# A change to a kernel

A Trainium2 kernel in Tile for eight cores. Each change is traced through the code before it is run; then its result is given, and at the end why.

## The inputs

From the reference program:

~~~python
kernel_name = 'mk_conv_attn_hybrid_d2_conv_nchw512_r4_289ad9'
~~~

The reference program's inputs, by name, type and shape, before any split over the cores:

~~~text
x: bfloat16 [16, 128, 16, 16]
L0_conv_Wq: bfloat16 [16, 128]
L0_conv_bq: bfloat16 [16]
L0_conv_Wk: bfloat16 [16, 128]
L0_conv_bk: bfloat16 [16]
L0_conv_Wv: bfloat16 [128, 128]
L0_conv_bv: bfloat16 [128]
L0_conv_gamma: bfloat16 [1]
L1_attn_Wq: bfloat16 [128, 128]
L1_attn_Wk: bfloat16 [128, 128]
L1_attn_Wv: bfloat16 [128, 128]
L1_attn_Wo: bfloat16 [128, 128]
L1_ffn_router_w: bfloat16 [128, 8]
L1_ffn_router_b: bfloat16 [8]
L1_ffn_w1: bfloat16 [8, 128, 256]
L1_ffn_b1: bfloat16 [8, 256]
L1_ffn_wg: bfloat16 [8, 256, 256]
L1_ffn_bg: bfloat16 [8, 256]
L1_ffn_wv: bfloat16 [8, 256, 256]
L1_ffn_bv: bfloat16 [8, 256]
L1_ffn_w2: bfloat16 [8, 256, 128]
L1_ffn_b2: bfloat16 [8, 128]
~~~

## The kernel

This version passes the check below.

~~~python
import contextlib
import ml_dtypes
import numpy as np
from concourse.libnrt import PhysicalAddress, get_dma_mask_from_physical, logical_to_physical_core_id
from concourse import mybir
ORDER = """
pQ00:0 st1 rp:1 pK00:2 pK01:3 v0:4 K00@A pQ01:5 Q00@V ln1 kr00_3@G kr00_2@V kr00_1@V Q01@A ns S2:0 kr00_0@G
sc1 V0@A S1:1 K01@A S0:5 M1 S3:4 kr01_0@G fl1:3 F0:2 F1:2 kr01_1@G aT1@A M0 S4:2 kr01_2@G v1:3 pQ11:1 M3
kr01_3@G V1@A q200:5 Q11@A S6:3 M2 q2c00@A pK11:4 pQ10:1 E1:5 K11@A M6 q201:0 Q10@A S7:4 kr11_0@G X1 M4 E0:1
kr11_2@G S12:3 q2c01@A kr11_1@G M7 pK10:5 X0 S5:2 kr11_3@G E3:0 K10@A M5 E2:1 X3 PV0:4 kr10_3@G S13:5 M12
PV1:4 X2 kr10_0@G q210:2 PV3:4 kr10_1@G M13 S11:0 q2c10@A S8:1 kr10_2@G E6:2 M11 z PV2:4 E7:5 X6 S9:3 M8 E5:0
X7 PV6:4 S10:2 M9 X5 E4:1 PV7:4 M10 S15:5 X4 wc PV5:4 q230:0 M15 S14:3 q2c30@A PV4:4 q220:2 nrm0 E13:0 q2c20@A
E12:5 X13 M14 E11:2 nfl0:4 X12 E10:1 ot0@V E9:0 X11 add0 q231:5 xr0@V X9 PV12:4 E8:3 q2c31@V PV13:4 X10 raw0
fst0 PV9:4 E14:5 X8 PV10:4 E15:1 xf0@V pow0 PV11:4 PV8:4 dot0 X15 sca@V F2:3 X14 PV15:4 score0 F3:3 ms0 F4:3
xfl0:3 PV14:4 F5:5 xT0@A F6:5 nrm1 F7:5 exs0 GQ0:3 tl GQ2:5 G0 GQ7:4 GQ1:1 nfl1:0 g0:2 dg01 ot1@V SI0 gx0 add1
gt0:0 SI7 GQ3:3 dg03 gtc0@V VQ0:2 xr1@V SI1 VQ1:4 AC0 g1:0 SI2 dg02 GQ4:1 gx1@A fst1 W0 T0 SI3 g3:2 AC1 VQ2:0
pow1 hi1@A g2:5 gx3@A GQ6:3 lo1@V GQ5:4 gx2@A AC2 scb@G hl1:2 W1 SI6 xf1@V VQ6:5 SI5 VQ5:0 AC6 dot1 VQ4:3 vc5
VQ7:4 ms1 score1 SI4 xfl1:5 W6 AC5 W2 xT1@A AC4 VQ3:1 tanh GQ8:5 vc3 GQ15:0 G1 GQ12:3 SI8 GQ13:2 AC3 W5 SI15
GQ14:5 W4 SI13 AC7 GQ11:0 dg11 SI14 g4:1 W3 gx4 SI12 W7 GQ9:5 dg13 SI11 yo0 g5:4 VQ9:1 SI9 gx5@V GQ10:3 dg12
VQ8:0 SI10 AC9 g7:5 VQ10:4 gx7@A gt1:2 AC8 VQ11:3 g6:1 vc11 VQ14:5 gtc1@V AC10 VQ15:0 gx6@A W8 AC11 W9 AC15
vc14 T1 VQ12:1 VQ13:4 AC14 AC12 W11 W15 AC13 W10 W12 W14 W13 yo1
"""
AXES = ("core_a", "core_b", "hbm")
F32 = mybir.dt.float32
F16 = mybir.dt.float16
BF16 = mybir.dt.bfloat16
ACT = mybir.ActivationFunctionType
ALU = mybir.AluOpType
AX = mybir.AxisListType
def input_shard_spec():
    s = {"x": (AXES, None, None, None)}
    for n in ("w1", "wg", "wv"):
        s["L1_ffn_" + n] = (AXES, None, None)
    for n in ("b1", "bg", "bv"):
        s["L1_ffn_" + n] = (AXES, None)
    return s
def _constants():
    eye = np.eye(128, dtype=np.float32)
    idx = np.arange(128)
    blk = (idx[:, None] // 4 == idx[None, :] // 4).astype(np.float32) * 0.25
    small = np.zeros((128, 4), np.float32)
    small[:, 1] = 1e-5
    small[:, 2] = (idx % 32 == 16).astype(np.float32)
    small[:, 3] = -0.5
    c32 = np.concatenate([blk, small], axis=1)
    dT = eye.copy()
    dT[127, :] = -1.0
    dT[:, 127] = 0.0
    e127 = np.zeros((128, 128), np.float32)
    e127[0, 127] = 1.0
    cbf = np.concatenate([eye, dT, e127], axis=1).astype(ml_dtypes.bfloat16)
    return c32, cbf, eye.astype(np.float16), eye
def kernel(tc, ins, outs):
    nc = tc.nc
    out = outs[0]
    groups = [list(range(8))]
    c32d, cbfd, cfhd, cidd = (nc.inline_tensor(a, name=n) for a, n in zip(_constants(), ("c32d", "cbfd", "cfhd", "cidd")))
    ET = mybir.EngineType
    with (
        tc.manual_schedule(engines={ET.PE, ET.DVE, ET.Activation, ET.Pool}),
        tc.sbuf_pool(name="const", bufs=1) as cp,
        tc.sbuf_pool(name="work", bufs=1) as wp,
        tc.sbuf_pool(name="rot", bufs=3) as rp,
        tc.psum_pool(name="pr", bufs=2) as prp,
        tc.psum_pool(name="b0", bufs=1) as bp0,
        tc.psum_pool(name="b1", bufs=1) as bp1,
        tc.psum_pool(name="b2", bufs=1) as bp2,
        tc.psum_pool(name="b3", bufs=1) as bp3,
        tc.psum_pool(name="b4", bufs=1) as bp4,
        tc.psum_pool(name="b5", bufs=1) as bp5,
    ):
        def bank(pool, name):
            return lambda shape, dt=F32: pool.tile(shape, dt, name=name, tag=name)
        pr = bank(prp, "pr")
        banks = [bank(p, f"b{i}") for i, p in enumerate((bp0, bp1, bp2, bp3, bp4, bp5))]
        pl, pm = banks[0], banks[1]
        def pair(i):
            n = [0]
            def f(shape, dt=F32):
                n[0] += 1
                return banks[i + n[0] % 2](shape, dt)
            return f
        pe, ps = pair(2), pair(4)
        mm = nc.tensor.matmul
        x = cp.tile([128, 2, 256], BF16, name="x")
        c32 = cp.tile([128, 132], F32, name="c32")
        idf_ = cp.tile([128, 128], F32, name="idf")
        cbf = cp.tile([128, 3, 128], BF16, name="cbf")
        idh = cp.tile([128, 128], F16, name="idh")
        l0w = cp.tile([128, 2, 128], BF16, name="l0w")
        l0T = cp.tile([128, 2, 4, 32], BF16, name="l0T")
        lkT = cp.tile([128, 16], BF16, name="lkT")
        cols = cp.tile([128, 2], BF16, name="cols")
        bkb = cp.tile([128, 16], BF16, name="bkb")
        bvb = cp.tile([128, 128], BF16, name="bvb")
        brow = cp.tile([128, 768], BF16, name="brow")
        rbb = cp.tile([128, 8], BF16, name="rbb")
        aw = cp.tile([128, 4, 128], BF16, name="aw")
        w1 = cp.tile([128, 256], BF16, name="w1")
        wgv = cp.tile([128, 2, 2, 256], BF16, name="wgv")
        rw = cp.tile([128, 8], BF16, name="rw")
        b2 = cp.tile([128, 128], BF16, name="b2")
        w2 = cp.tile([128, 8, 2, 128], BF16, name="w2")
        B1, BG = 0, 256
        blk, idf = c32[:, 0:128], idf_[:]
        zeps, eps, kone, mhalf = c32[:, 128:130], c32[:, 129:130], c32[:, 130:131], c32[:, 131:132]
        idb, dT, e127 = cbf[:, 0], cbf[:, 1], cbf[:, 2]
        V_, A_, G_, T_ = nc.vector, nc.scalar, nc.gpsimd, nc.tensor
        kT = wp.tile([128, 4, 4, 32], F16, name="kT")
        wqk = cp.tile([128, 2, 8, 32], BF16, name="wqk")
        wvo = cp.tile([128, 2, 128], BF16, name="wvo")
        Kms = [wp.tile([128, 2, 4, 256], F16, name=f"Km{b}") for b in range(2)]
        V = wp.tile([128, 4, 8, 17], F16, name="V")
        nms = [[wp.tile([128, 2, 4, 32], F16, name=f"nm{b}{g}") for g in range(2)] for b in range(2)]
        gts = [wp.tile([128, 256], F16, name=f"gt{b}") for b in range(2)]
        colf = cp.tile([128, 2], F32, name="colf")
        rwf = wp.tile([128, 8], F32, name="rwf")
        ones = wp.tile([128, 128], BF16, name="ones")
        wz = wp.tile([128, 256], BF16, name="wz")
        def warm(n, tile=None):
            t = pl([128, 256]) if tile is None else tile
            for _ in range(n):
                mm(t[:, 0:256], wz[:, 0:128], wz[:], start=True, stop=True)
        A_.preload_act_table_set("natural_log_exp_and_others")
        nc.sync.dma_start(out=x[:], in_=ins["x"].rearrange("b c h w -> c b (h w)"))
        A_.dma_start(out=c32[:], in_=c32d[:, :])
        V_.memset(l0w[:, 1], 0.0)
        V_.memset(wz[:], 0.0)
        V_.memset(l0T[:, 1], 0.0)
        V_.memset(brow[:], 0.0)
        V_.memset(Kms[0][:], 0.0)
        G_.dma_start(out=l0w[32:48, 1, :], in_=ins["L0_conv_Wq"][:, :])
        G_.dma_start(out=l0w[0:16, 1, :], in_=ins["L0_conv_Wk"][:, :])
        nc.sync.dma_start(out=cbf[:], in_=cbfd[:, :].rearrange("p (a c) -> p a c", a=3))
        A_.dma_start(out=l0w[:, 0, :], in_=ins["L0_conv_Wv"][:, :])
        nc.sync.dma_start(out=idh[:], in_=cfhd[:, :])
        G_.memset(cols[:], 0.0)
        G_.dma_start(out=bkb[:], in_=ins["L0_conv_bk"][:].unsqueeze(0).to_broadcast([128, 16]))
        G_.dma_start(out=bvb[:], in_=ins["L0_conv_bv"][:].unsqueeze(0).to_broadcast([128, 128]))
        for r in (0, 32, 64):
            G_.dma_start(out=cols[r:r + 16, 0:1], in_=ins["L0_conv_bq"][:].unsqueeze(1))
        G_.dma_start(out=cols[:, 1:2], in_=ins["L0_conv_gamma"][:].unsqueeze(0).to_broadcast([128, 1]))
        for i, n in enumerate(("Wq", "Wk", "Wv", "Wo")):
            nc.sync.dma_start(out=aw[:, i, :], in_=ins["L1_attn_" + n][:, :])
        nc.sync.dma_start(out=w1[:], in_=ins["L1_ffn_w1"].rearrange("e c h -> c (e h)"))
        nc.sync.dma_start(out=brow[0:1, B1:B1 + 256], in_=ins["L1_ffn_b1"][:, :])
        nc.sync.dma_start(out=wgv[:, :, 0], in_=ins["L1_ffn_wg"].rearrange("e (k p) f -> p (e k) f", p=128))
        nc.sync.dma_start(out=wgv[:, :, 1], in_=ins["L1_ffn_wv"].rearrange("e (k p) f -> p (e k) f", p=128))
        nc.sync.dma_start(out=brow[0:1, BG:BG + 256], in_=ins["L1_ffn_bg"][:, :])
        nc.sync.dma_start(out=brow[0:1, BG + 256:BG + 512], in_=ins["L1_ffn_bv"][:, :])
        nc.sync.dma_start(out=rw[:], in_=ins["L1_ffn_router_w"][:, :])
        nc.sync.dma_start(out=rbb[:], in_=ins["L1_ffn_router_b"][:].unsqueeze(0).to_broadcast([128, 8]))
        nc.sync.dma_start(out=idf_[:], in_=cidd[:, :])
        nc.sync.dma_start(out=w2[:], in_=ins["L1_ffn_w2"].rearrange("e (k p) d -> p e k d", p=128))
        Rs = [pr([128, 4, 128]) for _ in range(2)]
        xt = x[:].rearrange("p b (t n) -> p (b t) n", n=128)
        xn = wp.tile([128, 2, 256], F16, name="xn")
        xlo = wp.tile([128, 2, 256], F16, name="xlo")
        x32 = wp.tile([128, 2, 256], F32, name="x32")
        xnt = xn[:].rearrange("p b (t n) -> p (b t) n", n=128)
        xlot = xlo[:].rearrange("p b (t n) -> p (b t) n", n=128)
        sts = [wp.tile([128, 6], F32, name=f"st{b}") for b in range(2)]
        mvs = [wp.tile([128, 2], F32, name=f"mv{b}") for b in range(2)]
        gss = [wp.tile([128, 3], F32, name=f"gs{b}") for b in range(2)]
        grss = [wp.tile([128, 1], F32, name=f"grs{b}") for b in range(2)]
        warm(12)
        for b in range(2):
            V_.bn_stats(sts[b][:], x[:, b])
        for b in range(2):
            V_.bn_aggr(mvs[b][:], sts[b][:])
        for b in range(2):
            V_.scalar_tensor_tensor(mvs[b][:, 1:2], mvs[b][:, 0:1], mvs[b][:, 0:1], mvs[b][:, 1:2], op0=ALU.mult, op1=ALU.add)
        for t in range(4):
            mm(Rs[t // 2][:, t % 2], xt[:, t], idb, start=(t % 2 == 0), stop=False, skip_group_check=True)
        warm_t = pl([128, 256])
        warm(1, warm_t)
        l0p = pe([128, 2, 128], BF16)
        gps = [pm([128, 2]), ps([128, 2])]
        mm(gps[0][:], blk, mvs[0][:], start=True, stop=True)
        for i in (1, 0):
            T_.transpose(l0p[:, i], l0w[:, i], idb)
        mm(gps[1][:], blk, mvs[1][:], start=True, stop=True)
        warm(4, warm_t)
        V_.memset(kT[:], 0.0)
        V_.memset(wqk[:], 0.0)
        lnvs = [wp.tile([128, 1], F32, name=f"glnv{b}") for b in range(2)]
        def gn_stats(b):
            V_.tensor_tensor(gss[b][:, 0:2], gps[b][:], zeps, op=ALU.add)
            V_.scalar_tensor_tensor(gss[b][:, 2:3], gss[b][:, 0:1], gss[b][:, 0:1], gss[b][:, 1:2], op0=ALU.mult, op1=ALU.subtract)
            A_.activation(lnvs[b][:], gss[b][:, 2:3], ACT.Ln, scale=-1.0)
            A_.activation(grss[b][:], lnvs[b][:], ACT.Exp, scale=-0.5)
        def gn_apply(eng, dst, b):
            eng.tensor_scalar(dst, x[:, b], gss[b][:, 0:1], grss[b][:, 0:1], op0=ALU.subtract, op1=ALU.mult)
        gn_stats(0)
        V_.tensor_copy(lkT[:], l0p[:, 1, 0:16])
        V_.tensor_copy(l0T[:, 1, 0:3, 0:16], l0p[:, 1, 32:48].unsqueeze(1).to_broadcast([128, 3, 16]))
        A_.copy(l0T[:, 0].rearrange("p r d -> p (r d)"), l0p[:, 0])
        gn_stats(1)
        gn_apply(V_, xn[:, 0], 0)
        gn_apply(V_, xn[:, 1], 1)
        gn_apply(G_, x32[:, 0], 0)
        G_.tensor_tensor(xlo[:, 0], x32[:, 0], xn[:, 0], op=ALU.subtract)
        G_.memset(V[:], 1.0)
        for g in range(2):
            G_.memset(nms[0][g][:], 0.0)
        G_.memset(ones[:], 1.0)
        G_.tensor_copy(rwf[:], rw[:])
        G_.memset(b2[:], 0.0)
        for g in range(2):
            G_.memset(nms[1][g][:], 0.0)
        for b in range(2):
            G_.memset(gts[b][:], 0.0)
        G_.memset(Kms[1][:], 0.0)
        nc.sync.dma_start(out=b2[0:8, :], in_=ins["L1_ffn_b2"][:, :])
        vT = wp.tile([128, 4, 128], F16, name="vT")
        q = wp.tile([128, 4, 128], F16, name="q")
        vkT = wp.tile([128, 2, 128], F16, name="vkT")
        qb = [q[:, 2 * b:2 * b + 2].rearrange("p a b -> p (a b)") for b in range(2)]
        tt = [range(2 * b, 2 * b + 2) for b in range(2)]
        kps, vps, qps, vkps = [], [], [], []
        def l0_kv(b):
            kp = pm([128, 2, 16])
            vp = ps([128, 2, 128])
            for t in tt[b]:
                mm(kp[:, t - 2 * b], xnt[:, t], lkT[:], start=True, stop=True)
            for t in tt[b]:
                mm(vp[:, t - 2 * b], xnt[:, t], l0T[:, 0].rearrange("p r d -> p (r d)"), start=True, stop=True)
            V_.tensor_tensor(
                kT[:, 2 * b:2 * b + 2, 0:3, 0:16],
                kp[:].unsqueeze(2).to_broadcast([128, 2, 3, 16]),
                bkb[:].unsqueeze(1).unsqueeze(1).to_broadcast([128, 2, 3, 16]), op=ALU.add)
            A_.copy(vT[:, 2 * b:2 * b + 2], vp[:])
        def l0_q(b):
            qp = pe([128, 256])
            mm(qp[:], l0T[:, 1].rearrange("p r d -> p (r d)"), xn[:, b], start=True, stop=True)
            A_.activation(qb[b], qp[:], ACT.Identity, bias=colf[:, 0:1])
            qps.append(qp)
        def l0_qlo(b):
            V_.scalar_tensor_tensor(qb[b][32:64], qps[b][32:64], colf[32:64, 0:1], qb[b][32:64], op0=ALU.add, op1=ALU.subtract)
        def l0_vk(b):
            vkp = ps([128, 128])
            for t in tt[b]:
                mm(vkp[:], kT[:, t].rearrange("p r d -> p (r d)"), bvb[:], start=(t == 2 * b), stop=False)
            for t in tt[b]:
                mm(vkp[:], kT[:, t].rearrange("p r d -> p (r d)"), vT[:, t], start=False, stop=(t == 2 * b + 1))
            vkps.append(vkp)
        def l0_vkT(b):
            V_.tensor_scalar(vkT[:, b], vkps[b][:], colf[:, 1:2], None, op0=ALU.mult)
            V_.scalar_tensor_tensor(vkT[64:96, b], vkps[b][64:96], colf[64:96, 1:2], vkT[64:96, b], op0=ALU.mult, op1=ALU.subtract)
        def l0_add(b, src, last=False):
            for t in tt[b]:
                mm(Rs[b][:, t % 2], src[:, t], vkT[:, b] if last else idh[:], start=False, stop=last, skip_group_check=True)
        l0_kv(0)
        A_.copy(colf[:], cols[:])
        l0_q(0)
        l0_kv(1)
        l0_vk(0)
        l0_vkT(0)
        l0_q(1)
        l0_add(0, xnt)
        l0_add(0, xlot)
        l0_qlo(0)
        l0_add(1, xnt)
        gn_apply(V_, x32[:, 1], 1)
        mp = pl([128, 2, 128])
        w1m = wp.tile([128, 2, 128], F16, name="w1m")
        wown = wp.tile([128, 512], BF16, name="wown")
        wall = wp.tile([128, 8, 512], BF16, name="wall")
        for k in range(2):
            mm(mp[:, k], brow[:, B1 + 128 * k:B1 + 128 * k + 128], e127, start=(k == 0), stop=False, skip_group_check=True)
            mm(mp[:, k], w1[:, 128 * k:128 * k + 128], dT, start=False, stop=(k == 1), skip_group_check=True)
        A_.copy(w1m[:], mp[:])
        awp = pm([128, 4, 128], BF16)
        for i in range(4):
            T_.transpose(awp[:, i], aw[:, i], idb)
        awv = awp[:].rearrange("p i (h d) -> p i h d", d=16)
        A_.mul(wqk[:, 0, :, 0:16], awv[:, 0], 0.25)
        A_.copy(wqk[:, 1, :, 0:16], awv[:, 1])
        A_.copy(wvo[:], awp[:, 2:4])
        l0_add(0, q, True)
        l0_vk(1)
        def stats(src, name):
            mvt = wp.tile([128, 2, 2], F32, name=f"{name}mv")
            bss = [wp.tile([128, 6], F32, name=f"{name}bs{i}") for i in range(2)]
            for i in range(2):
                V_.bn_stats(bss[i][:], src[:, i])
            for i in range(2):
                V_.bn_aggr(mvt[:, i], bss[i][:])
            return mvt
        def rstd(mvt, name, pw=False):
            rs = wp.tile([128, 2], F32, name=f"{name}rs")
            t = wp.tile([128, 2], F32, name=f"{name}ve")
            if pw:
                V_.tensor_scalar(t[:], mvt[:, :, 1], 1e-5, None, op0=ALU.add)
                G_.tensor_tensor(rs[:], t[:], mhalf.to_broadcast([128, 2]), op=ALU.pow)
            else:
                A_.activation(t[:], mvt[:, :, 1], ACT.Ln, bias=eps)
                A_.activation(rs[:], t[:], ACT.Exp, scale=-0.5)
            return rs
        def scale(src, mvt, rs, name):
            xl = wp.tile([128, 2, 128], F16, name=f"{name}xl")
            for i in range(2):
                V_.tensor_scalar(xl[:, i], src[:, i], mvt[:, i, 0:1], rs[:, i:i + 1], op0=ALU.subtract, op1=ALU.mult)
            return xl
        def flip(xl, pool, eng, name):
            tp = pool([128, 2, 128], F16)
            for i in range(2):
                T_.transpose(tp[:, i], xl[:, i], idh[:])
            a = wp.tile([128, 256], F16, name=name)
            (eng.copy if eng is A_ else eng.tensor_copy)(a[:], tp[:].rearrange("p t n -> p (t n)"))
            return a
        m0 = stats(Rs[0], "a0")
        r0 = rstd(m0, "a0")
        V_.tensor_tensor(xlo[:, 1], x32[:, 1], xn[:, 1], op=ALU.subtract)
        l0_qlo(1)
        fp = pl([128, 512])
        mm(fp[:], e127, brow[:, BG:BG + 512], start=True, stop=False)
        for k in range(2):
            mm(fp[:], w1m[:, k], wgv[:, k].rearrange("p a f -> p (a f)"), start=False, stop=(k == 1))
        A_.copy(wown[:], fp[:])
        with tc.collective(replica_groups=groups, shared_outs=[wall[:]], sems=1) as cc:
            (recv,) = cc.sems
            inc = cc.remote_dma_broadcast_einops(wall[:], wown[:], remote_sem=recv, repeat="R p f -> S p R f")
            cc.wait_inc(recv, inc, acquire=[wall[:]])
        l0_add(1, xlot)
        aa = []
        xl0 = scale(Rs[0], m0, r0, "a0")
        l0_vkT(1)
        aa.append(flip(xl0, pm, A_, "at0"))
        l0_add(1, q, True)
        POOL_PRODUCTS, Q2_PARTS, SPLIT = (3, 5, 11, 14), [[(0, 1), (2, 3)], [(0, 1, 2, 3)], [(0, 1, 2, 3)], [(0, 1), (2, 3)]], (0, 1)
        ENG = {"A": A_, "V": V_, "G": G_}
        on = [None]
        def copy(dst, src):
            eng = ENG[on[0] or "A"]
            (eng.copy if eng is A_ else eng.tensor_copy)(dst, src)
        def sb(shape, dt, name):
            return [wp.tile(shape, dt, name=f"{name}{b}") for b in range(2)]
        Qs, Ks = sb([128, 2, 256], F16, "Q"), sb([128, 2, 256], F16, "K")
        xrs, xfs = sb([128, 2, 128], F32, "xr"), sb([128, 2, 128], F32, "xf")
        xhs = sb([128, 2, 128], F16, "xh")
        scs, tops, exs, msks, ds = (sb([128, 2, 8], F32, n) for n in ("sc", "top", "ex", "msk", "d"))
        zs, Gs = sb([128, 2, 1], F32, "z"), sb([128, 2, 8], F16, "G")
        ves, rss = sb([128, 2], F32, "fve"), sb([128, 2], F32, "frs")
        dgs = sb([128, 4, 2, 2, 128], F16, "dg")
        xTs, ons, ots, yos = sb([128, 256], F16, "fT"), sb([128, 2, 8, 16], F16, "on"), sb([128, 2, 128], F16, "ot"), sb([128, 256], BF16, "yo")
        rls = sb([128, 2, 8, 1], F32, "rl")
        th, om = (wp.tile([128, 2, 8], F32, name=n) for n in ("th", "om"))
        rwc = wp.tile([128, 8], F32, name="rwc")
        rwp = wp.tile([128, 2, 8], F16, name="rwp")
        hls = sb([128, 2, 2, 128], F16, "hl")
        hlT = sb([128, 2, 2, 128], F16, "hlT")
        every = wp.tile([128, 8, 256], BF16, name="every")
        last = [wp.tile([128, 3 + h, 256], BF16, name=f"last{h}") for h in range(2)]
        ov = out.rearrange("(r b) c h w -> b c r (h w)", b=2)
        aa.append(wp.tile([128, 256], F16, name="at1"))
        P = {}
        fills, alloc = {}, list(banks)
        def taking(k):
            def f(*a):
                fills.pop(k, None)
                return alloc[k](*a)
            return f
        for k in range(6):
            banks[k] = taking(k)
        units = [(b, g, j) for b in range(2) for g in range(2) for j in range(4)]
        q2of, ln1, mts, ys, pts, xgs, sgs, acs, vcs, left = {}, {}, {}, {}, {}, {}, {}, {}, {}, {}
        def flat(t):
            return t.rearrange("p h d -> p (h d)")
        def project(n, k, w):
            b, g = int(n[2]), int(n[3])
            P[n] = banks[k]([128, 256])
            mm(P[n][:], flat(wqk[:, w, 4 * g:4 * g + 4]), aa[b][:], start=True, stop=True)
        def s_pK(n, k):
            project(n, k, 1)
        def s_pQ(n, k):
            project(n, k, 0)
        def s_K(n, k):
            b, g = int(n[1]), int(n[2])
            if on[0] == "V":
                V_.tensor_scalar(Ks[b][:, g], P["p" + n][:], kone, None, op0=ALU.add)
            else:
                A_.activation(Ks[b][:, g], P["p" + n][:], ACT.Identity, bias=kone)
        def s_Q(n, k):
            b, g = int(n[1]), int(n[2])
            copy(Qs[b][:, g], P["p" + n][:])
        def s_kr(n, k):
            b, g, j = int(n[2]), int(n[3]), int(n[5])
            ENG[on[0]].tensor_copy(Kms[b][32 * j:32 * j + 32, g, j], Ks[b][32 * j:32 * j + 32, g])
        def s_v(n, k):
            b = int(n[1])
            P[n] = banks[k]([128, 2, 8, 16])
            for i in range(2):
                mm(flat(P[n][:, i]), aa[b][:, 128 * i:128 * i + 128], wvo[:, 0], start=True, stop=True)
        def s_V(n, k):
            b = int(n[1])
            copy(V[:, 2 * b:2 * b + 2, :, 0:16].rearrange("p t h d -> p (t h) d"), P[f"v{b}"][:].rearrange("p t h d -> p (t h) d"))
        def s_rp(n, k):
            P[n] = banks[k]([128, 8])
            mm(P[n][:], ones[:], rw[:], start=True, stop=True)
        def s_ns(n, k):
            V_.scalar_tensor_tensor(rwc[:], P["rp"][:], -1.0 / 128, rwf[:], op0=ALU.mult, op1=ALU.add)
        def s_wc(n, k):
            G_.tensor_copy(rwp[:, 0], rwc[:])
            G_.tensor_tensor(rwp[:, 1], rwc[:], rwp[:, 0], op=ALU.subtract)
        def s_st(n, k):
            ln1["m"] = stats(Rs[1], "a1")
        def s_ln(n, k):
            ln1["r"] = rstd(ln1["m"], "a1")
        def s_sc(n, k):
            if n == "sc1":
                ln1["x"] = scale(Rs[1], ln1["m"], ln1["r"], "a1")
                return
            b = "ab".index(n[2])
            for i in range(2):
                ENG[on[0]].tensor_scalar(xhs[b][:, i], xrs[b][:, i], mts[b][:, i, 0:1], rss[b][:, i:i + 1], op0=ALU.subtract, op1=ALU.mult)
        def transposes(n, k, srcs, rows=128):
            P[n] = banks[k]([128, 2, 128], F16)
            for i in range(2):
                T_.transpose(P[n][0:rows, i], srcs[i], idh[:])
        def s_fl(n, k):
            transposes(n, k, [ln1["x"][:, i] for i in range(2)])
        def s_aT(n, k):
            copy(aa[1][:], flat(P["fl1"][:]))
        def s_q2(n, k):
            gi = int(n[2])
            b, g = divmod(gi, 2)
            P[n] = banks[k]([128, 256])
            mm(P[n][:], flat(wqk[:, 0, 4 * g:4 * g + 4]), aa[b][:], start=True, stop=False, skip_group_check=True)
            for qt in range(2):
                mm(P[n][:, 128 * qt:128 * qt + 128], flat(nms[b][g][:, qt]), idh[:], start=False, stop=(qt == 1), skip_group_check=True)
        def s_q2c(n, k):
            gi, part = int(n[3]), int(n[4])
            t = wp.tile([128, 256], F16, name="q2t" + n[3:])
            copy(t[:], P["q2" + n[3:]][:])
            for j in Q2_PARTS[gi][part]:
                q2of[4 * gi + j] = t
        def s_S(n, k):
            b, g, j = units[int(n[1:])]
            P[n] = banks[k]([128, 2, 256])
            for qt in range(2):
                mm(P[n][:, qt], Qs[b][:, g, 128 * qt:128 * qt + 128], Kms[b][:, g, j], start=True, stop=True)
        def s_M(n, k):
            b, g, j = units[int(n[1:])]
            V_.tensor_reduce(nms[b][g][:, :, j, 16], P["S" + n[1:]][:], axis=AX.X, op=ALU.max, negate=True)
        def s_E(n, k):
            u = int(n[1:])
            b, g, j = units[u]
            P[n] = banks[k]([128, 2, 256])
            for kt in range(2):
                mm(P[n][:, kt], Kms[b][:, g, j, 128 * kt:128 * kt + 128], q2of[u][:], start=True, stop=True)
        def s_X(n, k):
            u = int(n[1:])
            pts[u] = wp.tile([128, 2, 256], F16, name=f"pt{u}")
            A_.activation(pts[u][:], P[f"E{u}"][:], ACT.Exp)
        def s_PV(n, k):
            u = int(n[2:])
            b, g, j = units[u]
            h = 4 * g + j
            if f"ops{b}" not in P:
                P[f"ops{b}"] = banks[k]([128, 2, 8, 17])
            for qt in range(2):
                for kt in range(2):
                    mm(P[f"ops{b}"][:, qt, h], pts[u][:, kt, 128 * qt:128 * qt + 128], V[:, 2 * b + kt, h], start=(kt == 0), stop=(kt == 1))
        def s_nrm(n, k):
            b = int(n[3])
            o = P[f"ops{b}"]
            V_.reciprocal(rls[b][:], o[:, :, :, 16:17])
            V_.tensor_tensor(ons[b][:], o[:, :, :, 0:16], rls[b][:].to_broadcast([128, 2, 8, 16]), op=ALU.mult)
        def s_nfl(n, k):
            transposes(n, k, [flat(ons[int(n[3])][:, i]) for i in range(2)])
        def s_ot(n, k):
            b = int(n[2])
            copy(ots[b][:], P[f"nfl{b}"][:])
        def s_add(n, k):
            b = int(n[3])
            for qt in range(2):
                mm(Rs[b][:, qt], ots[b][:, qt], wvo[:, 1], start=False, stop=True, skip_group_check=True)
        def s_xr(n, k):
            b = int(n[2])
            copy(xrs[b][:], Rs[b][:, 0:2])
        def s_hi(n, k):
            b = int(n[2])
            copy(hls[b][:, 0], xrs[b][:])
        def s_lo(n, k):
            b = int(n[2])
            ENG[on[0]].tensor_tensor(hls[b][:, 1], xrs[b][:], hls[b][:, 0], op=ALU.subtract)
        def s_hl(n, k):
            b = int(n[2])
            P[n] = banks[k]([128, 2, 2, 128], F16)
            for h in range(2):
                for i in range(2):
                    T_.transpose(P[n][:, h, i], hls[b][:, h, i], idh[:])
        def s_raw(n, k):
            b = int(n[3])
            for i in range(2):
                T_.transpose(Rs[b][:, 2 + i], xrs[b][:, i], idf)
        def s_fst(n, k):
            b = int(n[3])
            mts[b] = stats(xrs[b], f"f{b}")
            if b == 1:
                V_.tensor_scalar(ves[b][:], mts[b][:, :, 1], 1e-5, None, op0=ALU.add)
        def s_pow(n, k):
            b = int(n[3])
            if b == 0:
                A_.activation(ves[b][:], mts[b][:, :, 1], ACT.Ln, bias=eps)
                A_.activation(rss[b][:], ves[b][:], ACT.Exp, scale=-0.5)
            else:
                G_.tensor_tensor(rss[b][:], ves[b][:], mhalf.to_broadcast([128, 2]), op=ALU.pow)
        def s_xf(n, k):
            b = int(n[2])
            if SPLIT[b]:
                copy(hlT[b][:], P[f"hl{b}"][:])
            else:
                copy(xfs[b][:], Rs[b][:, 2:4])
        def s_dot(n, k):
            b = int(n[3])
            for i in range(2):
                o = Rs[b][:, 0, 8 * i:8 * i + 8]
                if SPLIT[b]:
                    for j, (h, w) in enumerate(((0, 0), (1, 0), (0, 1))):
                        mm(o, hlT[b][:, h, i], rwp[:, w], start=(j == 0), stop=(j == 2), skip_group_check=True)
                else:
                    mm(o, xfs[b][:, i], rwc[:], start=True, stop=True)
        def s_ms(n, k):
            G_.memset(xhs[int(n[2])][:, :, 127:128], 1.0)
        def s_score(n, k):
            b = int(n[5])
            for i in range(2):
                V_.scalar_tensor_tensor(scs[b][:, i], Rs[b][:, 0, 8 * i:8 * i + 8], rss[b][:, i:i + 1], rbb[:], op0=ALU.mult, op1=ALU.add)
            for i in range(2):
                V_.max(tops[b][:, i], scs[b][:, i])
            V_.tensor_tensor(ds[b][:], scs[b][:], tops[b][:, :, 0:1].to_broadcast([128, 2, 8]), op=ALU.subtract)
            V_.tensor_tensor(msks[b][:], scs[b][:], tops[b][:, :, 1:2].to_broadcast([128, 2, 8]), op=ALU.is_ge)
        def s_exs(n, k):
            A_.activation(exs[0][:], ds[0][:], ACT.Exp)
        def s_tanh(n, k):
            A_.activation(th[:], ds[1][:], ACT.Tanh, scale=0.5)
        def s_G(n, k):
            b = int(n[1])
            if b == 1:
                V_.tensor_scalar(om[:], th[:], -1.0, 1.0, op0=ALU.mult, op1=ALU.add)
                V_.reciprocal(om[:], om[:])
                V_.scalar_tensor_tensor(exs[1][:], th[:], 1.0, om[:], op0=ALU.add, op1=ALU.mult)
            V_.reduce_sum(zs[b][:], exs[b][:], axis=AX.X)
            V_.reciprocal(zs[b][:], zs[b][:])
            for i in range(2):
                V_.scalar_tensor_tensor(Gs[b][:, i], exs[b][:, i], zs[b][:, i], msks[b][:, i], op0=ALU.mult, op1=ALU.mult)
        def s_dg(n, k):
            b, e2 = int(n[2]), int(n[3])
            G_.tensor_tensor(
                dgs[b][:, e2],
                idh[:].unsqueeze(1).unsqueeze(1).to_broadcast([128, 2, 2, 128]),
                Gs[b][:, :, 2 * e2:2 * e2 + 2].unsqueeze(3).to_broadcast([128, 2, 2, 128]),
                op=ALU.mult,
            )
        def s_xfl(n, k):
            transposes(n, k, [xhs[int(n[3])][:, i] for i in range(2)])
        def s_xT(n, k):
            b = int(n[2])
            copy(xTs[b][:], flat(P[f"xfl{b}"][:]))
        def s_gt(n, k):
            transposes(n, k, [Gs[int(n[2])][:, i] for i in range(2)], 8)
        def s_gtc(n, k):
            b = int(n[3])
            copy(gts[b][0:8, :], flat(P[f"gt{b}"][0:8]))
        def s_g(n, k):
            p = int(n[1])
            b, e2 = divmod(p, 4)
            gb = P[n] = banks[k]([128, 2, 2, 128])
            for t in range(2):
                if e2 == 0:
                    for i in range(2):
                        mm(gb[:, t, i], Gs[b][:, t, i:i + 1].to_broadcast([128, 128]), idh[:], start=True, stop=True)
                else:
                    mm(flat(gb[:, t]), xhs[b][:, t], flat(dgs[b][:, e2, t]), start=True, stop=True)
        def s_gx(n, k):
            p = int(n[2])
            b, e2 = divmod(p, 4)
            xgs[p] = wp.tile([128, 2, 2, 128], F16, name=f"xg{p}")
            xgv = xgs[p][:].rearrange("p e t n -> p t e n")
            if e2 == 0:
                V_.tensor_tensor(xgv, P[f"g{p}"][:], xTs[b][:].rearrange("p (t n) -> p t n", t=2).unsqueeze(2).to_broadcast([128, 2, 2, 128]), op=ALU.mult)
            else:
                copy(xgv, P[f"g{p}"][:])
        def s_GQ(n, k):
            b, i = divmod(int(n[2:]), 8)
            P[n] = banks[k]([128, 2, 256])
            for f in range(2):
                mm(P[n][:, f], wall[:, i, 128 * f:128 * f + 128], xTs[b][:], start=True, stop=True)
        def s_SI(n, k):
            e = int(n[2:])
            sgs[e] = wp.tile([128, 2, 256], BF16, name=f"sg{e}")
            A_.activation(sgs[e][:], P[f"GQ{e}"][:], ACT.Silu)
        def s_VQ(n, k):
            e = int(n[2:])
            P[n] = banks[k]([128, 2, 256])
            for f in range(2):
                mm(P[n][:, f], wall[:, e % 8, 256 + 128 * f:384 + 128 * f], xgs[e // 2][:, e % 2].rearrange("p t n -> p (t n)"), start=True, stop=True)
        def s_vc(n, k):
            e = int(n[2:])
            vcs[e] = wp.tile([128, 2, 256], BF16, name=f"vc{e}")
            A_.copy(vcs[e][:], P[f"VQ{e}"][:])
        def s_AC(n, k):
            e = int(n[2:])
            acs[e] = wp.tile([128, 2, 256], BF16, name=f"ac{e}")
            if e in POOL_PRODUCTS:
                G_.tensor_tensor(acs[e][:], vcs[e][:], sgs[e][:], op=ALU.mult)
            else:
                V_.tensor_tensor(acs[e][:], P[f"VQ{e}"][:], sgs[e][:], op=ALU.mult)
        def s_W(n, k):
            e = int(n[1:])
            b, i = divmod(e, 8)
            if b not in ys:
                ys[b], left[b] = pr([128, 256]), 9
            left[b] -= 1
            for f in range(2):
                mm(ys[b][:], w2[:, i, f], acs[e][:, f], start=(left[b] == 8 and f == 0), stop=(left[b] == 0 and f == 1), skip_group_check=True)
        def s_T(n, k):
            b = int(n[1])
            left[b] -= 1
            mm(ys[b][:], b2[:], gts[b][:], start=False, stop=(left[b] == 0), skip_group_check=True)
        def s_F(n, k):
            if k not in fills:
                fills[k] = alloc[k]([128, 256])
            warm(1, fills[k])
        steps = {n[2:]: f for n, f in locals().items() if n.startswith("s_")}
        with contextlib.ExitStack() as stack:
            def s_z(n, k):
                for h in range(2):
                    G_.memset(last[h][:], 0.0)
            def s_tl(n, k):
                A_.preload_act_table_set("silu_and_others")
                P["cc"] = stack.enter_context(tc.collective(replica_groups=groups, shared_outs=[every[:], last[0][:], last[1][:]], sems=3))
            def s_yo(n, k):
                b, cc = int(n[2]), P["cc"]
                res = hlT[b][:, 0].rearrange("p t n -> p (t n)") if SPLIT[b] else flat(xfs[b])
                V_.tensor_tensor(yos[b][:], ys[b][:], res, op=ALU.add)
                if b == 1:
                    for arm in tc.SwitchCoreId([ET.Pool], n=128):
                        r = arm.logical % 8
                        phys = [logical_to_physical_core_id(arm.logical - r + i, arm.node_id_4) for i in range(8)]
                        masks = [get_dma_mask_from_physical(p, phys[0]) for p in phys]
                        root = PhysicalAddress.from_phys(phys[0], node_id=arm.node_id_4)
                        if r > 0:
                            cc.remote_dma(last[r // 4][:, r - (1, 4)[r // 4]], yos[1][:], remote_sem=cc.sems[1 + r // 4], pid=root.pnc, routing_id=arm.pa.rid, dma_engine_mask=masks[r])
                        else:
                            for h in range(2):
                                cc.wait_inc(cc.sems[1 + h], sum(m.bit_count() for m in masks[(1, 4)[h]:4 * h + 4]), acquire=[last[h][:]])
                    A_.dma_start(out=ov[1, :, 0], in_=yos[1][:])
                    for h in range(2):
                        nc.sync.dma_start(out=ov[1, :, (1, 4)[h]:4 * h + 4], in_=last[h][:])
                    return
                inc = cc.remote_dma_broadcast_einops(every[:], yos[0][:], remote_sem=cc.sems[0], repeat="R p f -> S p R f")
                cc.wait_inc(cc.sems[0], inc, acquire=[every[:]])
                nc.sync.dma_start(out=ov[0], in_=every[:])
            steps["yo"], steps["tl"], steps["z"] = s_yo, s_tl, s_z
            for tok in ORDER.split():
                tok, _, eng = tok.partition("@")
                n, _, k = tok.partition(":")
                on[0] = eng or None
                stem = max((s for s in steps if n.startswith(s) and n[len(s):][:1] in ("", *"0123456789ab")), key=len)
                steps[stem](n, int(k) if k else None)
~~~

## The check

Each version is built for the chip and then run in the instruction-level simulator with its race detector on. The run must end, and the outputs must be finite and agree with the reference within bounds. A version can fail by a data race, a semaphore race, a deadlock, NaN or inf, wrong values, a read of memory that it has not written, or a refusal by the build. The simulator fills memory that was never written with NaN and refuses most reads of bytes that still belong to an earlier tile. Tile gives a tile its slot at its first write; tiles of one tag take their slots in the order in which the code first writes them, while other ready work may be reordered; a deadlock over slots is found when the kernel is built.

## Change 1, to the kernel above

~~~diff
--- before.py
+++ after.py
@@ -4,21 +4,21 @@
 from concourse.libnrt import PhysicalAddress, get_dma_mask_from_physical, logical_to_physical_core_id
 from concourse import mybir
 ORDER = """
-pQ00:0 st1 rp:1 pK00:2 pK01:3 v0:4 K00@A pQ01:5 Q00@V ln1 kr00_3@G kr00_2@V kr00_1@V Q01@A ns S2:0 kr00_0@G
-sc1 V0@A S1:1 K01@A S0:5 M1 S3:4 kr01_0@G fl1:3 F0:2 F1:2 kr01_1@G aT1@A M0 S4:2 kr01_2@G v1:3 pQ11:1 M3
-kr01_3@G V1@A q200:5 Q11@A S6:3 M2 q2c00@A pK11:4 pQ10:1 E1:5 K11@A M6 q201:0 Q10@A S7:4 kr11_0@G X1 M4 E0:1
-kr11_2@G S12:3 q2c01@A kr11_1@G M7 pK10:5 X0 S5:2 kr11_3@G E3:0 K10@A M5 E2:1 X3 PV0:4 kr10_3@G S13:5 M12
-PV1:4 X2 kr10_0@G q210:2 PV3:4 kr10_1@G M13 S11:0 q2c10@A S8:1 kr10_2@G E6:2 M11 z PV2:4 E7:5 X6 S9:3 M8 E5:0
-X7 PV6:4 S10:2 M9 X5 E4:1 PV7:4 M10 S15:5 X4 wc PV5:4 q230:0 M15 S14:3 q2c30@A PV4:4 q220:2 nrm0 E13:0 q2c20@A
-E12:5 X13 M14 E11:2 nfl0:4 X12 E10:1 ot0@V E9:0 X11 add0 q231:5 xr0@V X9 PV12:4 E8:3 q2c31@V PV13:4 X10 raw0
-fst0 PV9:4 E14:5 X8 PV10:4 E15:1 xf0@V pow0 PV11:4 PV8:4 dot0 X15 sca@V F2:3 X14 PV15:4 score0 F3:3 ms0 F4:3
-xfl0:3 PV14:4 F5:5 xT0@A F6:5 nrm1 F7:5 exs0 GQ0:3 tl GQ2:5 G0 GQ7:4 GQ1:1 nfl1:0 g0:2 dg01 ot1@V SI0 gx0 add1
-gt0:0 SI7 GQ3:3 dg03 gtc0@V VQ0:2 xr1@V SI1 VQ1:4 AC0 g1:0 SI2 dg02 GQ4:1 gx1@A fst1 W0 T0 SI3 g3:2 AC1 VQ2:0
-pow1 hi1@A g2:5 gx3@A GQ6:3 lo1@V GQ5:4 gx2@A AC2 scb@G hl1:2 W1 SI6 xf1@V VQ6:5 SI5 VQ5:0 AC6 dot1 VQ4:3 vc5
-VQ7:4 ms1 score1 SI4 xfl1:5 W6 AC5 W2 xT1@A AC4 VQ3:1 tanh GQ8:5 vc3 GQ15:0 G1 GQ12:3 SI8 GQ13:2 AC3 W5 SI15
-GQ14:5 W4 SI13 AC7 GQ11:0 dg11 SI14 g4:1 W3 gx4 SI12 W7 GQ9:5 dg13 SI11 yo0 g5:4 VQ9:1 SI9 gx5@V GQ10:3 dg12
-VQ8:0 SI10 AC9 g7:5 VQ10:4 gx7@A gt1:2 AC8 VQ11:3 g6:1 vc11 VQ14:5 gtc1@V AC10 VQ15:0 gx6@A W8 AC11 W9 AC15
-vc14 T1 VQ12:1 VQ13:4 AC14 AC12 W11 W15 AC13 W10 W12 W14 W13 yo1
+pQ00:0 st1 rp:1 pK00:2 v0:3 pK01:4 K00@A pQ01:5 ns Q00@V ln1 kr00_2@G Q01@A kr00_3@G sc1 S2:0 V0@A kr00_0@G
+K01@A S3:5 kr00_1@G M2 S0:3 kr01_0@G fl1:4 S1:2 kr01_3@G M3 aT1@A S4:1 kr01_1@G pQ11:4 M1 pQ10:0 kr01_2@G
+q201:5 Q11@A Q10@A M0 v1:4 q2c01@A pK10:2 S7:0 V1@A E3:5 M4 K10@A q200:4 X3 S6:3 kr10_1@G M7 pK11:2 q2c00@A
+E2:1 kr10_0@G K11@A S5:5 M6 kr10_3@G E1:0 X2 kr10_2@G S8:2 M5 kr11_0@G E0:4 X1 S10:1 kr11_1@G M8 X0 PV2:3
+q210:5 PV3:3 S9:0 q2c10@A M10 S11:2 E6:5 M11 E5:4 X6 PV0:3 E4:1 kr11_2@V PV1:3 kr11_3@V X5 E7:2 M9 z S15:5 X4
+PV6:3 PV5:3 M15 S14:4 X7 q220:0 PV4:3 M14 S12:1 q2c20@A PV7:3 S13:2 nrm0 E11:0 wc E9:4 X11 E8:5 M13 nfl0:3 X9
+PV11:0 ot0@V q231:2 M12 X8 add0 PV9:0 E10:4 xr0@A q2c31@V PV8:0 q230:1 X10 fst0 raw0 E14:2 xf0@A E15:4 q2c30@V
+pow0 PV10:0 dot0 X15 sca@G E12:1 score0 X14 E13:5 PV15:0 F0:4 X12 PV14:0 F1:4 F2:4 exs0 X13 PV12:0 F3:4 G0 ms0
+F4:4 xfl0:1 tl PV13:0 F5:4 xT0@V F6:4 g0:5 dg01 nrm1 GQ1:1 GQ0:4 gx0 GQ2:2 SI0 dg02 nfl1:0 g1:3 ot1@V VQ0:5
+SI1 VQ1:4 AC0 gx1@A add1 dg03 GQ7:0 g2:1 xr1@A AC1 VQ2:3 SI2 W0 hi1@G fst1 g3:5 SI7 VQ3:2 lo1@G gx3@A GQ3:4
+AC2 W1 pow1 SI3 hl1:0 gx2@V VQ7:5 xf1@A W2 GQ5:4 scb@V vc7 VQ5:1 dot1 AC3 SI5 VQ4:0 ms1 AC7 gt0:5 GQ4:3 vc4
+score1 W3 SI4 xfl1:2 GQ6:4 gtc0@V W7 xT1@A AC5 AC4 VQ6:3 tanh SI6 GQ14:2 G1 T0 GQ15:5 SI14 W5 SI15 GQ12:4
+GQ13:2 SI12 GQ8:1 AC6 W4 dg13 SI8 g4:5 GQ11:4 SI13 gx4 W6 gt1:1 SI11 dg11 GQ9:3 yo0 g7:2 SI9 gtc1@V VQ8:5
+VQ9:4 gx7@A dg12 AC8 GQ10:1 g5:3 SI10 AC9 VQ15:2 W8 gx5@A VQ14:5 AC15 g6:4 VQ10:3 AC14 gx6@A VQ11:1 T1 vc10
+W15 AC11 VQ13:5 VQ12:4 AC10 AC13 W14 W11 AC12 W9 W13 W10 W12 yo1
 """
 AXES = ("core_a", "core_b", "hbm")
 F32 = mybir.dt.float32
@@ -328,7 +328,7 @@
         l0_vkT(1)
         aa.append(flip(xl0, pm, A_, "at0"))
         l0_add(1, q, True)
-        POOL_PRODUCTS, Q2_PARTS, SPLIT = (3, 5, 11, 14), [[(0, 1), (2, 3)], [(0, 1, 2, 3)], [(0, 1, 2, 3)], [(0, 1), (2, 3)]], (0, 1)
+        POOL_PRODUCTS, Q2_PARTS, SPLIT = (4, 7, 10), [[(0, 1), (2, 3)], [(0, 1, 2, 3)], [(0, 1, 2, 3)], [(0, 1), (2, 3)]], (0, 1)
         ENG = {"A": A_, "V": V_, "G": G_}
         on = [None]
         def copy(dst, src):
@@ -354,6 +354,15 @@
         last = [wp.tile([128, 3 + h, 256], BF16, name=f"last{h}") for h in range(2)]
         ov = out.rearrange("(r b) c h w -> b c r (h w)", b=2)
         aa.append(wp.tile([128, 256], F16, name="at1"))
+        nmp = {}
+        for gi, parts in enumerate(Q2_PARTS):
+            for part, js in enumerate(parts):
+                nm_ = nms[gi // 2][gi % 2]
+                if part:
+                    nm_ = wp.tile([128, 2, 4, 32], F16, name=f"nmx{gi}{part}")
+                    G_.memset(nm_[:], 0.0)
+                nmp[gi, part] = nm_
+                nmp.update({("u", 4 * gi + j): nm_ for j in js})
         P = {}
         fills, alloc = {}, list(banks)
         def taking(k):
@@ -428,7 +437,7 @@
             P[n] = banks[k]([128, 256])
             mm(P[n][:], flat(wqk[:, 0, 4 * g:4 * g + 4]), aa[b][:], start=True, stop=False, skip_group_check=True)
             for qt in range(2):
-                mm(P[n][:, 128 * qt:128 * qt + 128], flat(nms[b][g][:, qt]), idh[:], start=False, stop=(qt == 1), skip_group_check=True)
+                mm(P[n][:, 128 * qt:128 * qt + 128], flat(nmp[gi, int(n[3])][:, qt]), idh[:], start=False, stop=(qt == 1), skip_group_check=True)
         def s_q2c(n, k):
             gi, part = int(n[3]), int(n[4])
             t = wp.tile([128, 256], F16, name="q2t" + n[3:])
@@ -442,7 +451,7 @@
                 mm(P[n][:, qt], Qs[b][:, g, 128 * qt:128 * qt + 128], Kms[b][:, g, j], start=True, stop=True)
         def s_M(n, k):
             b, g, j = units[int(n[1:])]
-            V_.tensor_reduce(nms[b][g][:, :, j, 16], P["S" + n[1:]][:], axis=AX.X, op=ALU.max, negate=True)
+            V_.tensor_reduce(nmp["u", int(n[1:])][:, :, j, 16], P["S" + n[1:]][:], axis=AX.X, op=ALU.max, negate=True)
         def s_E(n, k):
             u = int(n[1:])
             b, g, j = units[u]
~~~

### Trace

1. The diff, hunk by hunk.
   - ORDER is replaced. It changes the issue order on PE, DVE, Activation and Pool, the bank suffixes (tags b0 to b5) and some engine letters (`kr11_2@V`, `sca@G`, `hi1@G`, `lo1@G`, `xT0@V`).
   - POOL_PRODUCTS goes from (3, 5, 11, 14) to (4, 7, 10), which decides the `vc` tiles.
   - A table `nmp` is added, with new SBUF tiles `nmx01` and `nmx31`, [128, 2, 4, 32] F16, memset on Pool.
   - `s_q2` reads `nmp[gi, int(n[3])]` instead of `nms[b][g]`.
   - `s_M` writes `nmp["u", unit]` instead of `nms[b][g]`.

2. The `nmp` keys. Q2_PARTS has two parts for gi 0 and gi 3.
   - gi 0: part 0 is `nms[0][0]` for units 0 and 1; part 1 is `nmx01` for units 2 and 3.
   - gi 1 and 2 keep `nms[0][1]` and `nms[1][0]` for units 4–7 and 8–11.
   - gi 3: part 0 is `nms[1][1]` for 12 and 13; part 1 is `nmx31` for 14 and 15.

   Tokens q200, q201, q210, q220, q230, q231 index (0,0), (0,1), (1,0), (2,0), (3,0), (3,1), and all six keys exist. The names `gi`, `part`, `nm_` do not begin with `s_`, so `steps` is unaffected.

3. Is every byte of the new tiles written before q201 transposes it through `idh`? `G_.memset(nm_[:], 0.0)` covers the whole tile and is traced before ORDER runs. M2 and M3 then fill column 16 of j = 2, 3. In `nms[0][0]` the j = 2, 3 slots keep the earlier zero memset. All columns are defined.

4. Is the score shift still right? E uses `Kms[b][:, g, j]`, which is zero outside rows 32j to 32j+31. For unit 3 only rows 96–127 matter, and row 112 carries −max from M3 against the one that `kone` puts in K. Rows of the other part meet zeros. E3 follows `q2c01@A`, which sets `q2of[2]` and `q2of[3]`; E1 and E0 follow q2c00. The value is unchanged.

5. Are the maxima ready? M2, M3 precede q201; M1, M0 precede q200; M4, M7, M6, M5 precede q210; M8, M10, M11, M9 precede q220; M15, M14 precede q231; M13, M12 precede q230 (M12 comes just after q231, which does not read it).

6. Space: two tiles of 2·4·32·2 = 512 B add 1024 B. The `vc` tiles fall from four to three, each 2·256·2 = 1024 B, so the net is 0. The q2c tokens keep the same six names.

7. Banks, first trips. Question: is any bank retaken before its last reader is issued?
   - b0: pQ00 read by Q00, S2 by M2, pQ10 by Q10, S7 by M7, E1 by X1, S9 by M9, q220 by q2c20, E11 by X11; each next taker follows its reader.
   - b1: rp/ns, S4/M4, E2/X2, S10/M10, E4/X4, S12/M12, q230/q2c30, E12/X12, xfl0.
   - b2: pK00/K00, S1/M1, pK10/K10, pK11/K11, S8/M8, S11/M11, E7/X7, S13/M13, q231/q2c31, E14/X14, GQ2.
   - b3: v0/V0, S0/M0, S6/M6, then ops0 with PV 2, 3, 0, 1, 6, 5, 4, 7, all before nrm0, then nfl0 and ot0 before g1.
   - b4: pK01/K01, fl1/aT1, pQ11/Q11, v1/V1, q200/q2c00, E0/X0, E5/X5, S14/M14, E9/X9, E10/X10, E15/X15, then fills.
   - b5: pQ01/Q01, S3/M3, q201/q2c01, E3/X3, S5/M5, q210/q2c10, E6/X6, S15/M15, E8/X8, E13/X13, g0.

   None is retaken early.

8. Banks, second half.
   - b0: ops1 gets PV 11, 9, 8, 10, 15, 14, 12, 13 before nrm1; then nfl1/ot1, GQ7/SI7, hl1/xf1, VQ4/vc4.
   - b1: xfl0/xT0, GQ1/SI1, g2/gx2, VQ5/AC5, GQ8/SI8, gt1/gtc1, GQ10/SI10, VQ11.
   - b2: GQ2/SI2, VQ3/AC3, xfl1/xT1, GQ14/SI14, GQ13/SI13, g7/gx7, VQ15.
   - b3: g1/gx1, VQ2/AC2, GQ4/SI4, VQ6/AC6, GQ9/SI9, g5/gx5, VQ10.
   - b4: fills F0 to F6 share one tile, then GQ0/SI0, VQ1/AC1, GQ3/SI3, GQ5/SI5, GQ6/SI6, GQ12/SI12, GQ11/SI11, VQ9/AC9, g6/gx6, VQ12.
   - b5: g0/gx0, VQ0/AC0, g3/gx3, VQ7/vc7, gt0/gtc0, GQ15/SI15, g4/gx4, VQ8/AC8, VQ14/AC14, VQ13.

   Every reader stands ahead of the retaking write, so waits only point backward in the order and no slot cycle forms.

9. Tag `pr`, two buffers. `ys[0]` first appears at W0, after score0, the last reader of `Rs[0]`; `ys[1]` at W8, after score1. Counts: W0, W1, W2, W3, W7, W5, T0, W4, W6 are nine, start at W0 and stop at W6, before yo0. W8, T1, W15, W14, W11, W9, W13, W10, W12 are nine, start at W8 and stop at W12.

10. `Rs` reuse: dot0 starts a group in the bank of `Rs[0]`. The Trainium skill's PSUM page says a first matmul clears written-bits over the whole bank but leaves other data. xr0 and xf0 have already read that data, and no accumulation is open. For b = 1, xr1 precedes dot1, and hl1, xf1 and wc precede it too.

11. Km and Q producers. S2 has kr00_2, S3 has kr00_3, S0 kr00_0, S1 kr00_1, S4 kr01_0, S7 kr01_3, S6 kr01_2, S5 kr01_1; S8 kr10_0, S10 kr10_2, S9 kr10_1, S11 kr10_3; S15 kr11_3, S14 kr11_2, S12 kr11_0, S13 kr11_1. Each copy follows its K token, and Q00, Q01, Q10, Q11 precede their users.

12. Engine legality: Pool may not touch PSUM. `sca@G` reads xrs, mts, rss and writes xhs; hi1 and lo1 read xrs and hls; all are SBUF. AC4, AC7, AC10 read `vcs` and `sgs`, with vc7, vc4, vc10 and SI7, SI4, SI10 ahead. `lo1@G` subtracts F16 from F32 into F16, the operand kinds of the earlier `xlo` Pool subtraction. `xT0@V` and `gx2@V` read PSUM on DVE and write SBUF. The kr copies on DVE have one input.

13. Router and FFN producers. sca then ms0 precede xfl0; scb then ms1 precede xfl1. dg01 precedes g1, dg02 g2, dg03 g3, dg11 g5, dg12 g6, dg13 g7. Each gx precedes its two VQs: gx7 before VQ15 and VQ14, gx5 before VQ10 and VQ11, gx6 before VQ13 and VQ12. pow1 follows fst1 and precedes scb and score1; tanh precedes G1.

14. Tables and collectives: the last Exp (X13, after exs0) comes before `tl` selects the silu set. `z` clears `last` before `tl` opens the collective; yo0 and yo1 follow, and their semaphore code is untouched.

15. Weighing: no place opened into a fault. The riskiest new access is q201 and q231 reading the split max tiles, closed by the whole-tile `G_.memset(nm_[:], 0.0)` and by M2, M3 and M14, M15 standing before them. The remaining doubt is a slip in a long order, so a pass is forecast.

Verdict before the run: it passes the check (chance of passing: 92 in 100).

### Result

The version passed the check.

## Why change 1 passed

A near version deadlocked:

~~~text
concourse.bass_interp.DeadlockException: Deadlock detected!
Tile nm01_429 (needed by I-430, InstMemset from kernel.py::363) is waiting for a slot of tag 'nm01' (without tag= or offset=, a tile's tag is its name) of pool 'work' (bufs=1); all of that tag's slots are held by nm01_152.
If the tiles on a line above must be live at the same time, raise bufs= for their tag or give some of them another tag.
Core 0, ins I-432, InstMemset from kernel.py::363 deadlocked waiting for instruction I-430, InstMemset from kernel.py::363 to start in instruction I-432
[cut]
~~~

From that version to this one:

~~~diff
--- before.py
+++ after.py
@@ -358,10 +358,10 @@
         for gi, parts in enumerate(Q2_PARTS):
             for part, js in enumerate(parts):
-                tile_ = nms[gi // 2][gi % 2]
+                nm_ = nms[gi // 2][gi % 2]
                 if part:
-                    tile_ = wp.tile([128, 2, 4, 32], F16, name=f"nm{gi}{part}")
-                    G_.memset(tile_[:], 0.0)
-                nmp[gi, part] = tile_
-                nmp.update({("u", 4 * gi + j): tile_ for j in js})
+                    nm_ = wp.tile([128, 2, 4, 32], F16, name=f"nmx{gi}{part}")
+                    G_.memset(nm_[:], 0.0)
+                nmp[gi, part] = nm_
+                nmp.update({("u", 4 * gi + j): nm_ for j in js})
         P = {}
         fills, alloc = {}, list(banks)
~~~

The place most likely to break was the pair of new tiles in pool `work`, which has `bufs=1`. There a tile's tag is its name, so two live tiles with one name compete for a single slot. The split tiles are named by `name=f"nmx{gi}{part}"`, giving nmx01 and nmx31. The older maxima tiles are named by `name=f"nm{b}{g}"`, giving nm00, nm01, nm10 and nm11. No name coincides.

The near version used `name=f"nm{gi}{part}"`, giving nm01 and nm31. nm01 is also the tile `nms[0][1]`, already written by a Pool memset and still needed by q210 and by M4 to M7. The message says so: nm01_429 waits for a slot of tag 'nm01' that nm01_152 holds. The new memset, I-430, could not start, and I-432, also a memset, waited for it. The later readers and writers of the old tile come after that memset in the code. nm31 met no older name. The rule, that without tag= or offset= a tile's tag is its name, is printed in the message. The rename of `tile_` to `nm_` is inert.

The data also hold: each new tile is zeroed whole, and M2, M3 precede q201 while M15, M14 precede q231.

The trace in hindsight. The forecast was right, and steps 3 to 5 rightly close the contents of the split tiles. Step 6 only added bytes: it never compared the new names with the existing tags, which is the place where the near version deadlocked. Step 8's "so waits only point backward in the order and no slot cycle forms" is true but rests on banks b0 to b5 alone, which steps 7 and 8 traced, not on the tags of `work`; the fact there is that nmx01 and nmx31 differ from nm00, nm01, nm10, nm11. Step 9 lists W5 before T0, but ORDER has T0 before W5; the count of nine, the start at W0 and the stop at W6 are unaffected. The pass settles the long order's remaining doubt for the checker; a run on the chip is not run.

To carry over. When a change adds tiles to a pool with `bufs=1` and builds their names by a format string, expand every name and compare it with the names of tiles still live in that pool, because without tag= or offset= a tile's tag is its name.
